# A change to a kernel

A Trainium2 kernel in raw Bass. Each change is traced through the code before it is run; then its result is given, and at the end why.

## The inputs

From the reference program:

~~~python
kernel_name = 'mk_gnn_ffn_d1_gnn_r16_6a6ccc'
~~~

The reference program's inputs, by name, type and shape:

~~~text
x: float32 [3125, 768]
src: int32 [50000]
dst: int32 [50000]
L0_gnn_W0: float32 [768, 768]
L0_gnn_al0: float32 [12, 64]
L0_gnn_ar0: float32 [12, 64]
L0_gnn_b0: float32 [768]
L0_gnn_W1: float32 [768, 768]
L0_gnn_al1: float32 [12, 64]
L0_gnn_ar1: float32 [12, 64]
L0_gnn_b1: float32 [768]
L0_gnn_W2: float32 [768, 768]
L0_gnn_al2: float32 [1, 768]
L0_gnn_ar2: float32 [1, 768]
L0_gnn_b2: float32 [768]
L0_ffn_Wr: float32 [8, 768]
L0_ffn_Wi: float32 [8, 192, 768]
L0_ffn_bi: float32 [8, 192]
L0_ffn_Wo: float32 [8, 768, 192]
L0_ffn_bo: float32 [8, 768]
~~~

## The kernel

This version passes the check below. Parts that the changes do not touch are left out, as marked.

~~~python
from contextlib import ExitStack
import concourse.bass as bass
from concourse import mybir
F32 = mybir.dt.float32
F32R = mybir.dt.float32r
BF16 = mybir.dt.bfloat16
I32 = mybir.dt.int32
U32 = mybir.dt.uint32
U8 = mybir.dt.uint8
ALU = mybir.AluOpType
ACT = mybir.ActivationFunctionType
AX_X = mybir.AxisListType.X
P = 128
N, D = 3125, 768
NE = 50000
NB = -(-N // P)
NPAD = NB * P
LAST = N - (NB - 1) * P
KC = D // P
ET = -(-NE // P)
HEADS = (12, 12, 1)
HMAX = max(HEADS)
G = 5
NBUF = 4
IN_ARENA = 3
ER_LEAD = 3
LOW = 256
FREE = 3
U = G * NBUF
VISITS = ET + NB - 1
V = -(-VISITS // G) * G
NG = V // G
NI = -(-NG // NBUF)
LAST_GROUPS = NG - (NI - 1) * NBUF
ROW = D + HMAX
PITCH = -(-(D + 2 * HMAX) // 64) * 64
SLOT = D + 2 * HMAX
# ... lines 38 to 43 stand in the diff
TOP = 2
LN_IN, LN_ADD, LN_OUT = 5, 5, 3
HELD = 12
NS = (TOP * N + EX * (P - 1)) // P
AHEAD_X = 4
EARLY = 16
K_ORDER = (1, 2, 3, 4, 5, 0)
NO_NODE = -1.0
SLOPE = 0.2
EPS = 1e-5
class Chain:
    def __init__(self, eng, sem):
        self.eng, self.sem, self.base, self.turns = eng, sem, 0, 0
    def link(self, instruction):
        self.mark(instruction)
        self.follow()
    def mark(self, instruction):
        instruction.then_inc(self.sem, 1)
        self.base += 1
    def follow(self):
        self.eng.wait_ge(self.sem, self.base + self.turns)
    def enter(self, turn, per):
        self.start, self.per, self.turns = self.base, per, turn * per
    def leave(self, trips):
        assert self.base - self.start == self.per, (self.base - self.start, self.per)
        self.turns, self.base = 0, self.start + trips * self.per
class Block:
    def __init__(self, c, i=None):
        self.q = c % 2
        self.n = c if i is None else i * 2 + c
        self.turn = c // 2 if i is None else i + c // 2
        self.reuse = i is not None or c >= 2
        self.rows = LAST if i is None and c == NB - 1 else P
        self.fixed = i is None
    def row0(self):
        return self.n * P
def gnn_ffn(nc, x, edges, gnn, ffn, out):
    with ExitStack() as ctx:
        def sb(name, shape, dt=F32):
            return ctx.enter_context(nc.sbuf_tensor(name, shape, dt))
        def sem(name):
            return ctx.enter_context(nc.semaphore(name))
        table = [nc.dram_tensor(f"table{l}", (NPAD, PITCH), F32, kind="Internal").ap()
                 for l, h in enumerate(HEADS)]
        normed = nc.dram_tensor("normed", (NPAD, D), F32, kind="Internal").ap()
        local = nc.dram_tensor("local", (V, P), U8, kind="Internal").ap()
        mixed = [nc.dram_tensor(f"mixed{l}", (NPAD, D), F32, kind="Internal").ap() for l in range(3)]
        PS = ctx.enter_context(nc.psum_tensor("PS", [P, 8, 512], F32))
        with nc.sbuf_tensor("arena_h", [P, 2 * IN_ARENA * G * SLOT], BF16) as arena_h:
            pass
        arena = sb("arena", [P, IN_ARENA * G * SLOT])
        with nc.sbuf_tensor("W_rest_r", [P, 3, KC, D + 2 * HMAX], F32R) as W_rest_r:
            pass
        W = sb("W", [P, 3, KC, D + 2 * HMAX])
        with nc.sbuf_tensor("parts", [P, RING, 2, ROW], F32R) as parts:
            with nc.sbuf_tensor("S_weighted", [P, NBUF, G, P], F32) as S_weighted:
                pass
        with nc.sbuf_tensor("iota_i", [P, V], I32) as iota_i:
            pass
        with nc.sbuf_tensor("xT_rest", [P, 2, D], F32R) as xT_rest:
            with nc.sbuf_tensor("local_rows", [P, 4 * P], BF16) as local_rows:
                below = EX * 2 * 2 * HALF - KC * (D + 2 * HMAX) - 2 * D - 2 * P
                with nc.sbuf_tensor("below_W", [P, below], F32) as below_W:
                    with nc.sbuf_tensor("W_lead", [P, KC, D + 2 * HMAX], F32R) as W_lead:
                        pass
        WoT = sb("WoT", [P, EX, 2, 2, HALF])
# ... lines 110 to 117 left out
        earlier = sb("earlier", [P, P])
# ... lines 119 to 134 left out
        b_of = sb("b_of", [1, NG, 8], I32)
        ends = sb("ends", [1, NB], I32)
        turns = sb("turns", [1, NS], U8)
        erm = sb("erm", [P, NB, 2 * HMAX])
        ert = sb("ert", [P, NB, HMAX])
        erp = sb("erp", [P, NB * 3 * 2 * HMAX], BF16)
        gm = sb("gm", [P, HMAX])
        gmb = sb("gmb", [P, 2, HMAX])
        with nc.sbuf_tensor("place_first", [P, TOP, EARLY, P], BF16) as place_first:
            pass
        S = sb("S", [P, NBUF, G, P], F32R)
        with nc.sbuf_tensor("local_b", [P, NBUF, G * P], U8) as local_b:
            with nc.sbuf_tensor("ST_b", [P, NBUF, G * P], BF16) as ST_b:
                pass
        ST = sb("ST", [P, NBUF, G, P])
        with nc.sbuf_tensor("place_last", [P, TOP, NB - EARLY, P], BF16) as place_last:
            pass
        apart = sb("apart", [P, G, P])
        wt = sb("wt", [P, NBUF, G, HMAX])
        wu = sb("wu", [P, G, 2 * HMAX])
        shift = sb("shift", [P, 1])
        own = sb("own", [P, 1])
        own_code = sb("own_code", [P, 1])
        local_codes = sb("local_codes", [P, 4 * P], U8)
        sums = sb("sums", [P, D])
        den = sb("den", [P, NB, HMAX])
        stats = sb("stats", [P, 2, 16])
        gate = sb("gate", [P, 96])
        def rows_buf(j, q, width=D):
            return arena[:, (2 * j + q) * D:(2 * j + q) * D + width]
        def zr(q, width):
            return arena[:, 12 * D + q * (D + 2 * HMAX):12 * D + q * (D + 2 * HMAX) + width]
        in0, in1, in2, xr, xT, x2 = (lambda q, j=j: rows_buf(j, q) for j in range(6))
        s_const = sem("s_const"); s_cload = sem("s_cload"); s_dst = sem("s_dst")
        s_prep = sem("s_prep"); s_cnt = sem("s_cnt"); s_tk = sem("s_tk"); s_tki = sem("s_tki")
        s_rows_k = sem("s_rows_k"); s_rows_f = sem("s_rows_f"); s_turned = sem("s_turned"); s_tables = sem("s_tables")
        s_w = [sem(f"s_w{l}") for l in range(3)]; s_waug = sem("s_waug"); s_al = sem("s_al"); s_al_next = sem("s_al_next")
        s_bias = sem("s_bias")
        s_last_bias = sem("s_last_bias"); s_bias_added = sem("s_bias_added")
        s_lgT = sem("s_lgT"); s_lgT_rows = sem("s_lgT_rows")
        s_filled = sem("s_filled")
        s_late_places = sem("s_late_places")
        s_base = sem("s_base"); s_x_kept = [sem("s_x_kept0"), sem("s_x_kept1")]
        s_in = [sem("s_in0"), sem("s_in1")]
        s_in_used = sem("s_in_used"); s_stat = sem("s_stat"); s_std = sem("s_std")
        s_rows = sem("s_rows"); s_xTp = sem("s_xTp"); s_xT = sem("s_xT"); s_zp = sem("s_zp"); s_zr = sem("s_zr")
# ... lines 181 to 187 stand in the diff
        s_S = sem("s_S"); s_apart = sem("s_apart"); s_ST = sem("s_ST"); s_er = sem("s_er"); s_pre = sem("s_pre")
        s_exp = sem("s_exp"); s_msg = sem("s_msg"); s_agg = sem("s_agg"); s_acc_free = [sem(f"s_acc_free{l}") for l in range(3)]
        s_sums = sem("s_sums"); s_sums_st = sem("s_sums_st")
        s_router = sem("s_router"); s_summed = sem("s_summed"); s_turnable = sem("s_turnable")
        s_ln_in = [sem(f"s_ln_in{j}") for j in range(LN_IN)]; s_bound = sem("s_bound")
        s_lg = sem("s_lg"); s_kept = [sem(f"s_kept{j}") for j in range(LN_OUT)]
        s_kept_x2 = [sem(f"s_kept_x2{j}") for j in range(LN_IN)]
        s_d = sem("s_d"); s_e = sem("s_e"); s_pairs = sem("s_pairs"); s_ranks = sem("s_ranks")
        s_onehots = sem("s_onehots"); s_slotted = sem("s_slotted"); s_numbered = sem("s_numbered"); s_tokens_p = sem("s_tokens_p"); s_routed = sem("s_routed")
        s_xg = [sem(f"s_xg{n}") for n in range(AHEAD_X)]; s_xgTp = sem("s_xgTp"); s_xgT = sem("s_xgT")
        s_up = sem("s_up"); s_gelu = sem("s_gelu"); s_hTp = sem("s_hTp"); s_hT = sem("s_hT"); s_down = sem("s_down")
        s_bi = sem("s_bi"); s_biased = sem("s_biased")
        s_y = sem("s_y"); s_added = [sem("s_added0"), sem("s_added1")]
        s_spare = sem("s_spare"); s_gated = sem("s_gated"); s_gates_p = sem("s_gates_p"); s_gates = sem("s_gates")
        s_dve = sem("s_dve"); s_acts = sem("s_acts"); s_pool = sem("s_pool"); s_den = sem("s_den"); s_tick_act = sem("s_tick_act"); s_tick_dve = sem("s_tick_dve")
        flat_PS = PS[:, :, :].rearrange("p b n -> p (b n)")
        AHEAD = U
        def sweep_nodes(eng, stages, chain=None, per=0, count=NB, rolled=True, start=0):
            def steps(i, ts):
                for t in ts:
                    for stage, lead in stages:
                        if i is not None or 0 <= t + lead < count:
                            stage(Block(t + lead, i))
            if not rolled:
                steps(None, range(-max(lead for _, lead in stages), count - min(lead for _, lead in stages)))
                return
            steps(None, range(start - max(lead for _, lead in stages), 2))
            trips = (count - 4) // 2
            with eng.Fori(1, 1 + trips) as i:
                if chain:
                    chain.enter(i - 1, per)
                steps(i, (0, 1))
            if chain:
                chain.leave(trips)
            steps(None, range(2 + 2 * trips, count - min(lead for _, lead in stages)))
        def free_again(eng, b, sem, l):
            if b.reuse:
                eng.wait_ge(sem, b.n + (NB * l - 1))
        def W_low(l, k):
            return W_rest_r[:, l, k, 0:z_width(l)]
        def turned_banks(l, q):
            return flat_banks(2 * ((q + min(l, 1)) % 2))
        def z_width(l):
            return D + 2 * HEADS[l]
        def flat_banks(b):
            return PS[:, b:b + 2, :].rearrange("p b n -> p (b n)")
        def sum_width(l):
            return D + max(HEADS[l], 2)
        def table_width(l):
            return D + (2 * HEADS[l] if HEADS[l] > 1 else 1)
        def slot_width(l):
            return D + 2 * HEADS[l]
        def group_rows(l, jj):
            w = slot_width(l)
            if jj < IN_ARENA:
                home = arena[:, jj * G * w:(jj + 1) * G * w]
            else:
                home = W[:, 0, :, :].rearrange("p k n -> p (k n)")[:, 0:G * w]
            return home.rearrange("p (u n) -> p u n", u=G)
        def edge_row(l, at):
            return group_rows(l, at // G)[:, at % G, :]
        def edge_heads(l, jj, n=1):
            return group_rows(l, jj)[:, :, D:D + n * HEADS[l]]
        def group_bank(jj):
            return PS[:, 4 + jj, :]
        def er_of(l, jj):
            return group_bank(jj)[:, 0:G * 2 * HEADS[l]].rearrange("p (g h) -> p g h", g=G)
        def er_parts(jj):
            return group_bank(jj)[:, 0:G * 6].rearrange("p (g h) -> p g h", g=G)
        def columns(jj):
# ... lines 258 to 263 stand in the diff
        def uses(jj):
            return NI if jj < LAST_GROUPS else NI - 1
        def prep(at, n):
            return ST[:, :, :, :].rearrange("p a b c -> p (a b c)")[:, at:at + n]
        def iota_f():
            return prep(0, V)
        def bk_f():
            return prep(V, V)
        def entered():
            return prep(2 * V, V)[0:NB - 1]
        def rows_f():
            return prep(3 * V, 4 * 2 * P)
        def tile_ends():
            return gate[:, 48:56].bitcast(I32)
        def tiles_below():
            return gate[:, 56:56 + NB - 1]
        def ert_flat(l):
            return ert[:, :, :].rearrange("p b h -> p (b h)")[:, 0:NB * HEADS[l]]
        def ln_buf(k):
            return arena[:, k * D:(k + 1) * D]
        def held_sums(b):
            return flat_W[:, bass.ds((b % HELD) * D + W_REST, D)]
        def ln_sum(b):
            return ln_buf(b % LN_IN) if b < NB - HELD else held_sums(b)
        def ln_loaded(b):
            of_buffer = range(b % LN_IN, b + 1, LN_IN)
            return s_ln_in[b % LN_IN], 16 * sum(2 if n < NB - HELD else 1 for n in of_buffer)
        def ln_kept(b):
            return ln_buf(LN_IN + b % LN_ADD)
        def ln_out(b):
            return ln_buf(LN_IN + LN_ADD + b % LN_OUT)
        def ln_xT(b):
            return ln_buf(LN_IN + LN_ADD + LN_OUT + b % 2)
        def ln_banks(b):
            return flat_banks(2 * ((b + 1) % 2))
        def ln_stored(sems, b, count):
            return sems[b % count], 16 * (b // count + 1)
        def f32(t):
            return t.bitcast(F32)
        sizes = dict.fromkeys(("lg", "pairs", "upto", "other", "rank"), NB * EX)
        sizes |= dict.fromkeys(("one", "t"), TOP * NB * EX)
        sizes |= dict.fromkeys(("best", "v0", "v1", "d", "e"), NB)
        sizes |= dict.fromkeys(("place", "slot", "whole", "whole_i", "gates", "low_gates"), TOP * NB)
        sizes |= dict.fromkeys(("rising", "slots", "last_slot", "first_slot", "slots_i", "base"), EX)
        sizes |= dict.fromkeys(("expert", "number", "row", "spare", "spare_number"), NS)
        sizes |= {"not_above": EX * EX, "ended": NS * EX, "real": 2, "own_number": 2}
# ... lines 310 to 348 left out
        def erm_flat(l):
            return erm[:, :, :].rearrange("p b h -> p (b h)")[:, 0:NB * 2 * HEADS[l]]
        block = ctx.enter_context(nc.Block())
        @block.sync
        def _(sp):
# ... lines 354 to 358 left out
            for l, h in enumerate(HEADS):
# ... lines 360 to 438 left out
        def _(pool):
# ... lines 440 to 464 left out
            def store(l):
                def run(b):
                    pool.wait_ge(s_zr, b.n + (NB * l + 1))
                    if HEADS[l] > 1:
# ... lines 469 to 486 left out
            def add_to_tokens(n):
                if n >= 3:
                    changed = nc.values_load_multi_w_load_instructions(
                        turns[0:1, n:n + 1], engines=[mybir.EngineType.Pool], min_val=0, max_val=16,
                        skip_runtime_bounds_check_because="a comparison of two experts, times 16")[1][0]
# ... lines 492 to 534 left out
        def _(act):
# ... lines 536 to 548 left out
            def make_xT(l, banks):
                def xt(b):
                    act.wait_ge(s_xTp, b.n + (NB * l + 1))
                    free_again(act, b, s_zp, l)
                    nc.scalar.activation(xT_lead(b.q), banks(b.q)[:, 0:D], ACT.Copy).then_inc(s_xT, 1)
# ... lines 554 to 559 left out
                def finish_rows(b):
                    if l == 0:
                        std(b, 0)
                    else:
                        act.wait_ge(s_stat, b.n + (NB * l + 1))
                        ac.link(nc.scalar.activation(in1(b.q), in1(b.q), ACT.Exp))
                        nc.scalar.activation(in1(b.q), in1(b.q), ACT.Identity, bias=eps[:, 1:2]).then_inc(s_std, 1)
                return finish_rows
            def lead_of_W(l, ks):
                if l:
                    act.wait_ge(s_waug, KC + l)
                for k in ks:
                    if l == 0:
                        act.wait_ge(s_waug, k + 1)
                    nc.scalar.activation(W_lead[:, k, 0:z_width(l)], W[:, l, k, 0:z_width(l)], ACT.Copy).then_inc(s_W_lead, 1)
            def node_sweep(l):
                xt = make_xT(l, lambda q: turned_banks(l, q))
                finish_rows = make_finish(l)
                def copy_z(b):
                    act.wait_ge(s_zp, b.n + (NB * l + 1))
                    if b.reuse:
                        act.wait_ge(s_stored[b.q], 16 * b.turn + 16 * (NB // 2 + (1 - b.q)) * l)
                    if l == 2 and b.reuse:
                        act.wait_ge(s_x_kept[b.q], 16 * b.turn)
                    free_again(act, b, s_tab, l)
                    nc.scalar.activation(zr(b.q, z_width(l)), flat_banks(4 + 2 * b.q)[:, 0:z_width(l)],
                                         ACT.Copy).then_inc(s_zr, 1)
                if l == 0:
                    lead_of_W(0, range(KC))
                else:
                    lead_of_W(l, K_ORDER[-1:])
                    finish_rows(Block(1))
                stages = [(xt, 1), (finish_rows, 2), (copy_z, 0)]
                sweep_nodes(act, stages, ac if l else None, 2, start=2 if l else 0)
            def edge_sweep(l):
                H = HEADS[l]
                def leading(g, i, jj):
                    for j in range(G):
                        at = jj * G + j
                        if at not in SPLIT[l]:
                            continue
                        n = SPLIT[l].index(at)
                        row = edge_row(l, at)
                        if H > 1:
                            act.wait_ge(s_msg, g * G + (V * l + j + 1))
                        else:
# ... lines 606 to 617 stand in the diff
                        engines=[mybir.EngineType.Activation], min_val=0, max_val=NB,
                        skip_runtime_bounds_check_because="b(k) is a sum of NB - 1 comparisons")[1]
                    with act.If(lo < hi):
                        with act.Fori(lo, hi) as b:
                            close(b)
                def close(b):
                    end = act.value_load(ends[0:1, bass.ds(b, 1)], min_val=0, max_val=V)
                    odd = b % 2
                    at = flat_PS[:, bass.ds(odd * 1024, 1024)].rearrange("p (c n) -> p c n", c=2)
                    total = HALF + max(H, 2)
                    act.wait_ge(s_agg, end + (V * l + AHEAD))
                    act.sem_inc(s_tick_act)
                    nc.scalar.activation(den[:, :, :].rearrange("p b h -> p (b h)")[:, bass.ds(b * H, H)],
                                         at[:, 1, total - H:total], ACT.Copy).then_inc(s_den, 1)
                    act.wait_ge(s_sums_st, b * 16 + 16 * (NB * l + 1))
                    act.sem_inc(s_tick_act)
                    home = held_sums(b) if l == 2 else sums[:, :]
                    nc.scalar.activation(home.rearrange("p (c n) -> p c n", c=2), at[:, :, 0:HALF], ACT.Copy).then_inc(s_sums, 1)
                    act.wait_ge(s_sums, b + (NB * l + 1))
                    act.wait_ge(s_den, b + (NB * l + 1))
                    act.sem_inc(s_tick_act)
                    nc.scalar.activation(at[:, :, 0:total], zeros[:, :].unsqueeze(2).broadcast_to([P, 2, total]),
                                         ACT.Copy).then_inc(s_acc_free[l], 1)
                    act.dma_start(mixed[l][bass.ds(b * P, P), :], home).then_inc(s_sums_st, 16)
                def weights(g, jj):
                    act.wait_ge(s_pre, g + (NG * l + 1))
                    if H > 1:
                        nc.scalar.activation(weights_of(l, jj), wt[:, jj, :, 0:H], ACT.Exp)
                    nc.scalar.activation(edge_heads(l, jj), wt[:, jj, :, 0:H], ACT.Exp).then_inc(s_exp, 1)
                def one_hots(g, jj):
                    act.wait_ge(s_agg, G * g + (V * l + AHEAD - (NBUF - 1) * G))
                    if l or not isinstance(g, int) or g:
                        act.wait_ge(s_S, g + NG * l)
                    for j in range(G):
                        o = nc.scalar.activation(apart[:, j, :], iota_row[:, :], ACT.Abs, scale=-1.0,
                                                 bias=dst_k[:, bass.ds(g * G + j, 1)])
                    o.then_inc(s_apart, 1)
                    act.wait_ge(s_apart, g + (NG * sum(h > 1 for h in HEADS[:l]) + 1))
                    nc.scalar.activation(S[:, jj, :, :], apart[:, :, :], ACT.Relu, scale=-1.0,
                                         bias=ones[:, 0:1]).then_inc(s_S, 1)
                def body(i, last, first=False):
                    groups = LAST_GROUPS if last else NBUF
                    for jj in range(groups):
                        g = NBUF * i + jj
                        leading(g, i, jj)
# ... lines 663 to 685 left out
            def normalise(b):
# ... lines 687 to 690 left out
                nc.scalar.activation(ln_out(b), ln_sum(b), ACT.Identity, scale=stats[:, b % 2, 15:16],
# ... lines 692 to 699 left out
            def turned_rows(b):
# ... lines 701 to 703 left out
                nc.scalar.activation(ln_xT(b), ln_banks(b)[:, 0:D], ACT.Copy).then_inc(s_xT, 1)
            def logits_rows(b):
# ... lines 706 to 708 left out
                nc.scalar.activation(logits_turned(b), ln_banks(b)[0:EX, 7 * P:8 * P], ACT.Copy).then_inc(s_lgT_rows, 1)
# ... lines 710 to 721 left out
            for j in range(TOP):
                act.wait_ge(s_slotted, j + 1)
                nc.scalar.activation(numbers()[:, 1, j], at_slot()[:, j], ACT.Copy,
                                     scale=routing("own_number")[:, 0:1]).then_inc(s_numbered, 1)
# ... lines 726 to 728 left out
            def copy_xT(b):
# ... lines 730 to 732 left out
                nc.scalar.activation(token_xT(b.q), flat_banks(0)[:, 0:D], ACT.Copy).then_inc(s_xgT, 1)
            sweep_nodes(act, [(gelu, 0), (copy_xT, 1)], count=NS)
        @block.tensor
        def _(pe):
# ... lines 737 to 770 left out
            def node_sweep(l):
# ... lines 772 to 794 left out
                H = HEADS[l]
# ... lines 796 to 800 left out
            def edge_sweep(l):
                H = HEADS[l]
                for bank in range(4):
                    nc.tensor.matmul(PS[:, bank, :], zeros_h[:, 0:P], zeros_h[:, :], start=True, stop=True)
                def words_of(g):
                    return nc.values_load_multi_w_load_instructions(
                        b_of[0:1, g:g + 1, 0:G].rearrange("o i j -> o (i j)"), engines=[mybir.EngineType.PE],
                        min_val=0, max_val=LOW * NB,
                        skip_runtime_bounds_check_because="b(k) is a sum of NB - 1 comparisons")[1]
# ... lines 810 to 826 left out
                def add_up(g, j, word):
# ... lines 828 to 834 left out
                    if at in SPLIT[l]:
                        n = SPLIT[l].index(at)
                        pe.wait_ge(s_rest, len(SPLIT[l]) * i + (n + 1 + split_before(l)))
                        onehot = S[:, jj, j, :]
                        rows = [parts[:, n, part, :] for part in range(2)]
# ... lines 840 to 844 left out
                    for c, n in ((0, HALF), (1, sum_width(l) - HALF)):
                        for row in rows:
                            o = nc.tensor.matmul(flat[:, bass.ds(bank + 512 * c, n)], onehot,
                                                 row[:, c * HALF:c * HALF + n], start=False, stop=True, skip_group_check=True)
# ... lines 849 to 931 left out
            def up(b):
                if b.q == 0:
                    experts[:] = nc.values_load_multi_w_load_instructions(
                        expert_at[0:1, bass.ds(b.turn, 1), 0:3].rearrange("o s j -> o (s j)"),
                        engines=[mybir.EngineType.PE], min_val=0, max_val=EX - 1,
                        skip_runtime_bounds_check_because="a sum of EX comparisons, limited to EX - 1")[1]
# ... lines 938 to 946 left out
            def down(b):
# ... lines 948 to 951 left out
                for c in range(2):
                    for j, rows in ((0, FH), (1, FH + 1)):
                        o = nc.tensor.matmul(PS[:, 4 + 2 * b.q + c, 0:HALF], hT(b.q)[0:rows, j * P:(j + 1) * P],
                                             flat[0:rows, bass.ds(e * (2 * D) + (2 * c + j) * HALF, HALF)],
# ... lines 956 to 972 left out
        def _(dve):
# ... lines 974 to 976 left out
            def augment(l, k, j):
                H = HEADS[l]
                link(nc.vector.tensor_tensor(product, W[:, l, k, 0:D], vectors(l, j), ALU.mult))
# ... lines 980 to 992 left out
            link(nc.vector.tensor_scalar(enter, iota_f()[:, 0:NB - 1], float(P), float(P), ALU.mult, ALU.add))
            link(nc.vector.tensor_scalar(visit, iota_row[:, 0:4], float(P), own[:, 0:1], ALU.mult, ALU.add))
            link(nc.vector.tensor_scalar(late, visit[0:tail, 3:4], float(VISITS), 1000.0 * P, ALU.is_ge, ALU.mult))
# ... lines 996 to 1013 left out
            link(nc.vector.tensor_tensor(tile[:, 0:3], visit[:, 0:3], PS[:, 1, 0:3], ALU.subtract))
            link(nc.vector.tensor_tensor(tile[0:tail, 3:4], visit[0:tail, 3:4], PS[0:tail, 1, 3:4], ALU.subtract))
            nc.vector.tensor_scalar(gate[:, 0:3].bitcast(U32), tile[:, 0:3], float(ET - 1), None, ALU.min).then_inc(s_tki, 1)
            nc.vector.tensor_scalar(gate[0:tail, 3:4].bitcast(U32), tile[0:tail, 3:4], float(ET - 1), None, ALU.min).then_inc(s_tki, 1)
            link(nc.vector.tensor_scalar(base[:, 0:3], PS[:, 1, 0:3], float(P), None, ALU.mult))
            link(nc.vector.scalar_tensor_tensor(out=base[0:tail, 3:4], in0=PS[0:tail, 1, 3:4], scalar=float(P), in1=late,
                                                op0=ALU.mult, op1=ALU.add))
# ... lines 1021 to 1029 left out
            link(nc.vector.scalar_tensor_tensor(out=words[:, 0:NG - ER_LEAD], in0=blocks[:, ER_LEAD:], scalar=float(LOW),
                                                in1=words[:, 0:NG - ER_LEAD], op0=ALU.mult, op1=ALU.add))
# ... lines 1032 to 1040 left out
            for c in range(4):
                n = min(P, V - c * P)
                link(nc.vector.tensor_scalar(local_rows[0:n, c * P:(c + 1) * P], rows_f()[0:n, (2 * c + 1) * P:(2 * c + 2) * P],
                                             base[0:n, c:c + 1], -1.0, ALU.subtract, ALU.max))
# ... lines 1045 to 1047 left out
            def tables():
                dve.wait_ge(s_turned, 1)
                link(nc.vector.tensor_copy(src_k[:, :], PS[:, 2, 0:V]))
                link(nc.vector.scalar_tensor_tensor(out=dst_k[:, :], in0=bk_f(), scalar=-float(P), in1=PS[:, 3, 0:V],
                                                    op0=ALU.mult, op1=ALU.add))
# ... lines 1053 to 1070 left out
            def moments(b, rows):
                st = stats[:, b.q, :]
                nc.vector.bn_stats(st[:, 0:6], rows[:, 0:HALF])
                link(nc.vector.bn_stats(st[:, 6:12], rows[:, HALF:D]))
                dve.sem_inc(s_tick_dve)
                nc.vector.bn_aggr(st[:, 12:14], st[:, 0:12]).then_inc(s_stat, 1)
            def normalise(b, rows, k):
# ... lines 1078 to 1080 left out
                link(nc.vector.tensor_scalar(xr(b.q), rows, st[:, 12:13], st[:, 15:16], ALU.subtract, ALU.mult))
            def den_flat(l):
                return den[:, :, :].rearrange("p b h -> p (b h)")[:, 0:NB * HEADS[l]]
            def denominators(l, first=0, last=NB):
                some = den_flat(l)[:, first * HEADS[l]:last * HEADS[l]]
# ... lines 1086 to 1088 left out
            def divided(b, u, l):
                H = HEADS[l]
                u = u.rearrange("p (h d) -> p h d", h=H)
                return nc.vector.tensor_tensor(
                    u, u, den_flat(l)[:, bass.ds(b.n * H, H)].unsqueeze(2).broadcast_to([P, H, D // H]), ALU.mult)
            def rest_of_W(l, ks, done):
                for n, k in enumerate(ks):
                    dve.wait_ge(s_W_lead, KC * l + done + n + 1)
                    nc.vector.tensor_tensor(W_low(l, k), W[:, l, k, 0:z_width(l)], f32(W_lead[:, k, 0:z_width(l)]),
                                            ALU.subtract).then_inc(s_W_rest, 1)
            def node_sweep(l):
                H = HEADS[l]
# ... lines 1101 to 1121 left out
                def end(b):
# ... lines 1123 to 1126 left out
                    if H > 1:
                        link(nc.vector.tensor_scalar(er, el, SLOPE, None, ALU.mult))
                    dve.sem_inc(s_tab, 1)
                def rest_of_rows(b):
                    dve.wait_ge(s_xT, b.n + (NB * l + 1))
                    nc.vector.tensor_tensor(xT_rest[:, b.q, :], turned_banks(l, b.q)[:, 0:D], f32(xT_lead(b.q)),
                                            ALU.subtract).then_inc(s_xT_rest, 1)
# ... lines 1134 to 1159 left out
                nc.vector.tensor_scalar(gmb[0:H, 0, 0:H], ident[0:H, 0:H], gmb[0:H, 1, 0:1], None,
                                        ALU.mult).then_inc(s_diag, 1)
# ... lines 1162 to 1166 left out
                if H > 1:
# ... lines 1168 to 1170 left out
                    link(nc.vector.scalar_tensor_tensor(out=first, in0=first, scalar=SLOPE, in1=first, op0=ALU.mult, op1=ALU.max))
                    link(nc.vector.tensor_scalar(first, first, -1.0, shift[:, 0:1], ALU.mult, ALU.add))
                    link(nc.vector.scalar_tensor_tensor(out=second, in0=ert3, scalar=SLOPE, in1=first, op0=ALU.mult, op1=ALU.add))
                    link(nc.vector.tensor_tensor(first, ert3, first, ALU.add))
                else:
                    link(nc.vector.tensor_copy(first, ert3))
                    link(nc.vector.tensor_tensor(ert3, ert3, highest, ALU.add))
                    link(nc.vector.scalar_tensor_tensor(out=second, in0=ert3, scalar=SLOPE, in1=ert3, op0=ALU.mult, op1=ALU.max))
                part = [erp[:, 0:NB * 6 * H].rearrange("p (b j h) -> p b j h", b=NB, j=3)[:, :, j, :] for j in range(3)]
                link(nc.vector.tensor_copy(part[0], e3))
                link(nc.vector.tensor_tensor(e3, e3, part[0], ALU.subtract))
                link(nc.vector.tensor_copy(part[1], e3))
                nc.vector.tensor_tensor(part[2], e3, part[1], ALU.subtract).then_inc(s_erm, 1)
            def edge_sweep(l):
                H = HEADS[l]
                def turned(g, i, jj):
                    dve.wait_ge(s_lb[jj // 2], 16 * i + 16 * (uses(jj - jj % 2) * l + 1))
                    nc.vector.tensor_scalar(ST_b[:, jj, :], local_b[:, jj, :], own_code[:, 0:1], None,
                                            ALU.is_equal).then_inc(s_ST, 1)
                def exponents(g, i, jj):
                    er = er_of(l, jj)
                    t, u = wt[:, jj, :, 0:H], wu[:, :, 0:H]
                    both = wu[:, :, 2:4]
                    def destination():
                        dve.wait_ge(s_er, g + (NG * l + 1))
                        dc.mark(nc.vector.tensor_reduce(both, er_parts(jj).rearrange("p g (t h) -> p g h t", t=3), AX_X, ALU.add))
                    def logits():
                        dc.follow()
                        for j in range(jj * G, (jj + 1) * G):
                            dve.wait_ge(s_z[j], 16 * i + 16 * (uses(jj) * l + 1))
                        dc.mark(nc.vector.tensor_tensor(u, edge_heads(l, jj), both[:, :, 0:1], ALU.add))
                    def leaky():
                        dc.follow()
                        dc.mark(nc.vector.scalar_tensor_tensor(out=u, in0=u, scalar=SLOPE, in1=u, op0=ALU.mult, op1=ALU.max))
                    def less_bound():
                        dc.follow()
                        dc.mark(nc.vector.tensor_tensor(u, u, both[:, :, 1:2], ALU.subtract))
                    def limit():
                        dc.follow()
                        nc.vector.tensor_scalar(t, u, 0.0, None, ALU.min).then_inc(s_pre, 1)
                    def both_logits():
                        dve.wait_ge(s_er, g + (NG * l + 1))
                        for j in range(jj * G, (jj + 1) * G):
                            dve.wait_ge(s_z[j], 16 * i + 16 * (uses(jj) * l + 1))
                        dc.mark(nc.vector.scalar_tensor_tensor(out=wu[:, :, 0:2 * H], in0=edge_heads(l, jj, 2), scalar=shift[:, 0:1],
                                                               in1=er, op0=ALU.subtract, op1=ALU.add))
                    def higher():
                        dc.follow()
                        nc.vector.tensor_tensor(t, u, wu[:, :, H:2 * H], ALU.max).then_inc(s_pre, 1)
                    if H > 1:
                        return both_logits, higher
                    return destination, logits, leaky, less_bound, limit
                def message(g, i, jj, j):
                    at = jj * G + j
                    row = edge_row(l, at)
                    if H > 1:
                        z = row[:, 0:D].rearrange("p (h d) -> p h d", h=H)
                        a = weights_of(l, jj)[:, j, :].unsqueeze(2).broadcast_to([P, H, D // H])
                        nc.vector.tensor_tensor(z, z, a, ALU.mult).then_inc(s_msg, 1)
                    elif at in SPLIT[l]:
                        nc.vector.tensor_scalar(S[:, jj, j, :], columns(jj), dst_k[:, bass.ds(g * G + j, 1)], None,
                                                ALU.is_equal).then_inc(s_msg, 1)
                        rest(g, i, jj, j)
                    else:
                        nc.vector.tensor_scalar(S_weighted[:, jj, j, :], columns(jj), dst_k[:, bass.ds(g * G + j, 1)],
                                                row[:, D:D + 1], ALU.is_equal, ALU.mult).then_inc(s_msg, 1)
                def rest(g, i, jj, j):
                    at = jj * G + j
                    n = SPLIT[l].index(at)
                    row = edge_row(l, at)
# ... lines 1241 to 1252 stand in the diff
                        dve.wait_ge(s_agg, G * g + (V * l + G))
                    for j in range(G):
                        message(g, i, jj, j)
                        if H > 1 and j >= 2 and jj * G + j - 2 in SPLIT[l]:
                            rest(g, i, jj, j - 2)
                        if j == 1 and turn_next:
                            turned(g + NBUF, i + 1, jj)
                        if steps and H > 1 and 1 <= j <= 2:
                            steps[j - 1]()
                        if steps and H == 1 and j <= 3:
                            steps[j]()
                        if steps and H == 1 and j == 3:
                            steps[4]()
                def body(i, left=NG):
                    for jj in range(min(NBUF, left)):
                        g = NBUF * i + jj
                        more = jj + 1 < left
                        steps = exponents(g + 1, i + (jj + 1) // NBUF, (jj + 1) % NBUF) if more else None
                        weigh(g, i, jj, steps, left > NBUF + jj)
                if H == 1:
                    for jj in range(NBUF):
                        o = nc.vector.tensor_copy(columns(jj), iota_row[:, :])
                    dc.link(o)
                for jj in range(NBUF - 1):
                    turned(jj, 0, jj)
                turned(NBUF - 1, 0, NBUF - 1)
                if H > 1:
                    rest_of_W(l + 1, K_ORDER[:-1], 0)
                if H == 1:
                    for q in range(2):
                        dve.wait_ge(s_stored[q], 16 * (NB // 2 + 1 - q) * (l + 1))
                    for jj in range(2):
                        o = nc.vector.memset(group_rows(l, jj)[:, :, D + 1:D + 2], 1.0)
                    dc.link(o)
                for step in exponents(0, 0, 0):
                    step()
                if H == 1:
                    for q in range(2):
                        dve.wait_ge(s_x_kept[q], 16 * (NB // 2 + 1 - q))
                    for jj in range(2, NBUF):
                        o = nc.vector.memset(group_rows(l, jj)[:, :, D + 1:D + 2], 1.0)
                    dc.link(o)
                body(0)
                with dve.Fori(1, NI - 2) as i:
                    dc.enter(i - 1, (1 if H > 1 else 4) * NBUF)
                    body(i)
                dc.leave(NI - 3)
                body(NI - 2, NBUF + LAST_GROUPS)
                body(NI - 1, LAST_GROUPS)
            for l in range(3):
                node_sweep(l)
                edge_sweep(l)
            def bound(b):
# ... lines 1306 to 1308 left out
                nc.vector.scalar_tensor_tensor(out=st[:, 14:15], in0=st[:, 12:13], scalar=-1.0, in1=st[:, 15:16],
                                               op0=ALU.mult, op1=ALU.mult).then_inc(s_bound, 1)
            def summed(b):
# ... lines 1312 to 1315 left out
                nc.vector.scalar_tensor_tensor(out=u, in0=u, scalar=den_flat(2)[:, b:b + 1], in1=ln_kept(b),
                                               op0=ALU.mult, op1=ALU.add).then_inc(s_summed, 1)
# ... lines 1318 to 1323 left out
                nc.vector.bn_stats(st[:, 0:6], u[:, 0:HALF])
                link(nc.vector.bn_stats(st[:, 6:12], u[:, HALF:D]))
# ... lines 1326 to 1330 left out
            def constants():
                link(ts(rising, iota_row[:, 0:EX], -1.0, float(EX), ALU.mult, ALU.add))
# ... lines 1333 to 1336 left out
                link(ts(spare, iota_row[:, 0:NS], 0.0, own[:, 0:1], ALU.mult, ALU.add))
# ... lines 1338 to 1341 left out
            def choose(b0, b1, choices):
# ... lines 1343 to 1354 left out
                for j in choices:
                    link(reduce(v[j], scores, AX_X, ALU.max))
                    link(tt(t, scores, over_experts(v[j]), ALU.is_equal))
                    link(tt(t, t, ranked, ALU.mult))
                    link(reduce(best, t, AX_X, ALU.max))
                    link(tt(one[:, j], ranked, over_experts(best), ALU.is_equal))
                    if j == 0:
                        link(nc.vector.scalar_tensor_tensor(out=of_blocks(routing("lg")), in0=one[:, 0], scalar=-3.0e38, in1=scores,
                                                            op0=ALU.mult, op1=ALU.add))
# ... lines 1364 to 1366 left out
                if b1 == NB:
                    last = one[:, :, n - 1, :]
                    link(ts(last, last, real, None, ALU.mult))
                tt(of_blocks(routing("pairs")), one[:, 0], one[:, 1], ALU.add).then_inc(s_pairs, 1)
                link(tt(routing("d")[:, b0:b1], v[1], v[0], ALU.subtract))
            def places_of_pairs(b0, b1, part):
                w = (b1 - b0) * EX
                cols = slice(b0 * EX, b1 * EX)
# ... lines 1375 to 1386 left out
                link(tt(rank, upto, PS[:, 5, cols], ALU.subtract))
                link(tt(rank, rank, PS[:, 5, 256 + b0 * EX:256 + b1 * EX], ALU.add))
            def places_in_slots(b0, b1):
                w = (b1 - b0) * EX
                cols = slice(b0 * EX, b1 * EX)
# ... lines 1392 to 1395 left out
                link(tt(t, by_choice("one")[:, :, cols], rank.unsqueeze(1).broadcast_to([P, TOP, w]), ALU.mult))
# ... lines 1397 to 1400 left out
                link(nc.vector.scalar_tensor_tensor(out=place, in0=whole, scalar=-float(P), in1=place, op0=ALU.mult, op1=ALU.add))
# ... lines 1402 to 1435 left out
            link(tt(t, not_above, slots.unsqueeze(1).broadcast_to([P, EX, EX]), ALU.mult))
            link(reduce(last_slot, t, AX_X, ALU.add))
            link(tt(first_slot, last_slot, slots, ALU.subtract))
            t = routing("t").rearrange("p (m e) -> p m e", e=EX)
            link(tt(t, routing("one").rearrange("p (m e) -> p m e", e=EX),
                    first_slot.unsqueeze(1).broadcast_to([P, TOP * NB, EX]), ALU.mult))
# ... lines 1442 to 1448 left out
            for j in range(TOP):
# ... lines 1450 to 1452 left out
                tt(numbers()[:, 0, j], at_slot()[:, j], iota_row[:, 0:NB].unsqueeze(2).broadcast_to(shape),
                   ALU.mult).then_inc(s_onehots, 1)
# ... lines 1455 to 1457 left out
            number, row = routing("number"), routing("row")
            link(ts(number, PS[:, 6, 0:NS], float(P), None, ALU.mult))
# ... lines 1460 to 1469 left out
            link(ts(turns[0:1, 1:NS], ended[:, 0:NS - 1, 0], 16.0, None, ALU.mult))
# ... lines 1471 to 1473 left out
            link(tt(row, number, routing("spare_number"), ALU.subtract))
            link(nc.vector.scalar_tensor_tensor(out=row, in0=number, scalar=0.0, in1=row, op0=ALU.is_gt, op1=ALU.mult))
            tt(target_of[:, :], row, spare, ALU.add).then_inc(s_gates, 1)
# ... lines 1477 to 1481 left out
            link(tt(gates[:, 1], routing("e"), gates[:, 0], ALU.mult))
            link(nc.vector.tensor_copy(parts_of_gate[0], gates))
            link(tt(low_gates, gates, parts_of_gate[0], ALU.subtract))
            link(nc.vector.tensor_copy(parts_of_gate[1], low_gates))
            link(tt(parts_of_gate[2], low_gates, parts_of_gate[1], ALU.subtract))
            gates_bank = PS[:, 5, 0:3 * TOP * NB].rearrange("p (w j b) -> p w j b", w=3, j=TOP)
            link(nc.vector.tensor_copy(gates_bank, gate_parts()))
            for j in range(TOP):
                shape = [P, 3, NB, NS]
                tt(at_gate()[:, :, j], at_slot()[:, j].unsqueeze(1).broadcast_to(shape),
                   gates_bank[:, :, j].unsqueeze(3).broadcast_to(shape), ALU.mult).then_inc(s_gated, 1)
# ... lines 1493 to 1499 left out
            def copy_y(b):
# ... lines 1501 to 1505 left out
                nc.vector.tensor_scalar(zr(b.q, D).rearrange("p (c d) -> p c d", c=2),
                                        PS[:, 4 + 2 * b.q:6 + 2 * b.q, 0:HALF], gate_of[:, bass.ds(b.n, 1)], None,
                                        ALU.mult).then_inc(s_y, 1)
# ... lines 1509 to 1514 left out
            def add_bias(b):
                if b.q == 0:
                    owners[:] = nc.values_load_multi_w_load_instructions(
                        expert_at[0:1, bass.ds(b.turn, 1), 1:3].rearrange("o s j -> o (s j)"),
                        engines=[mybir.EngineType.DVE], min_val=0, max_val=EX - 1,
                        skip_runtime_bounds_check_because="a sum of EX comparisons, limited to EX - 1")[1]
# ... lines 1521 to 1529 left out
def kernel(**inputs):
# ... lines 1531 to 1535 left out
    def laid_out(name):
# ... lines 1537 to 1547 left out
        if name == "L0_ffn_Wo":
            a = a.reshape(EX, 2, HALF, 2, FH).transpose(4, 0, 1, 3, 2)
# ... lines 1550 to 1560 left out
~~~

## The check

Each version is built for the chip and then run in the instruction-level simulator with its race detector on. The run must end, and the outputs must be finite and agree with the reference within bounds. A version can fail by a data race, a semaphore race, a deadlock, NaN or inf, wrong values, a read of memory that it has not written, or a refusal by the build. The simulator fills memory that was never written with NaN and refuses most reads of bytes that still belong to an earlier tile.

## Change 1, to the kernel above

~~~diff
--- before.py
+++ after.py
@@ -38,6 +38,7 @@
 HALF = D // 2
 SPLIT = ((2, 7, 10, 12, 17), (2, 7, 10, 12, 17), (1, 4, 7, 11, 14, 17))
 RING = 6
+HIGH_AT = 316
 EX, FF = 8, 192
 F = EX * FF
 FH = FF // 2
@@ -181,7 +182,7 @@
         s_tab = sem("s_tab"); s_stored = [sem("s_stored0"), sem("s_stored1")]
         s_W_lead = sem("s_W_lead"); s_W_rest = sem("s_W_rest"); s_xT_rest = sem("s_xT_rest")
         s_gmT = sem("s_gmT"); s_diag = sem("s_diag"); s_gmB = sem("s_gmB"); s_erm = sem("s_erm")
-        s_leading = sem("s_leading"); s_rest = sem("s_rest"); s_ones = sem("s_ones")
+        s_leading = sem("s_leading"); s_rest = sem("s_rest"); s_high = sem("s_high"); s_ones = sem("s_ones")
         s_tick = sem("s_tick")
         s_z = [sem(f"s_z{j}") for j in range(U)]
         s_dl = sem("s_dl"); s_local = sem("s_local"); s_lb = [sem(f"s_lb{j}") for j in range(NBUF // 2)]
@@ -258,6 +259,11 @@
             return group_bank(jj)[:, P:2 * P]
         def weights_of(l, jj):
             return group_bank(jj)[:, 2 * P:2 * P + G * HEADS[l]].rearrange("p (g h) -> p g h", g=G)
+        def high_copy(l):
+            w = (D + HEADS[l] if HEADS[l] > 1 else D) // 4
+            return PS[:, 4:8, HIGH_AT:HIGH_AT + w]
+        def four(a):
+            return a.rearrange("p (c n) -> p c n", c=4)
         def split_before(l):
             left_out = [sum(at >= LAST_GROUPS * G for at in x) for x in SPLIT[:l]]
             return NI * sum(len(x) for x in SPLIT[:l]) - sum(left_out)
@@ -606,12 +612,19 @@
                             act.wait_ge(s_exp, g + (NG * l + 1))
                         act.wait_ge(s_agg, U * i + (V * l + at + 1))
                         if H > 1:
-                            nc.scalar.activation(parts[:, n, 0, 0:D + H], row[:, 0:D + H], ACT.Copy).then_inc(s_leading, 1)
+                            wide = D + H
+                            nc.scalar.activation(parts[:, n, 0, 0:wide], row[:, 0:wide], ACT.Copy).then_inc(s_high, 1)
                         else:
                             weight = row[:, D:D + 1]
                             nc.scalar.activation(parts[:, n, 0, D:D + 2], weight.broadcast_to([P, 2]), ACT.Copy)
+                            wide = D
                             nc.scalar.activation(parts[:, n, 0, 0:D], row[:, 0:D], ACT.Copy,
-                                                 scale=weight).then_inc(s_leading, 1)
+                                                 scale=weight).then_inc(s_high, 1)
+                        splits = len(SPLIT[l]) * i + (n + split_before(l))
+                        act.wait_ge(s_high, splits + 1)
+                        if l or n or not isinstance(i, int) or i:
+                            act.wait_ge(s_rest, splits)
+                        nc.scalar.activation(high_copy(l), four(f32(parts[:, n, 0, 0:wide])), ACT.Copy).then_inc(s_leading, 1)
                 def close_blocks(g):
                     lo, hi = nc.values_load_multi_w_load_instructions(
                         b_g[0:1, bass.ds(g, 1), 0:2].rearrange("o g j -> o (g j)"),
@@ -1241,12 +1254,12 @@
                     dve.wait_ge(s_leading, len(SPLIT[l]) * i + (n + 1 + split_before(l)))
                     high, low = (parts[:, n, part, :] for part in range(2))
                     if H > 1:
-                        nc.vector.tensor_tensor(low[:, 0:D + H], row[:, 0:D + H], f32(high[:, 0:D + H]), ALU.subtract).then_inc(s_rest, 1)
+                        nc.vector.tensor_tensor(four(low[:, 0:D + H]), four(row[:, 0:D + H]), high_copy(l), ALU.subtract).then_inc(s_rest, 1)
                     else:
                         weight = row[:, D:D + 1]
                         nc.vector.tensor_tensor(low[:, D:D + 2], weight.broadcast_to([P, 2]), f32(high[:, D:D + 2]), ALU.subtract)
-                        nc.vector.scalar_tensor_tensor(out=low[:, 0:D], in0=row[:, 0:D], scalar=weight,
-                                                       in1=f32(high[:, 0:D]), op0=ALU.mult, op1=ALU.subtract).then_inc(s_rest, 1)
+                        nc.vector.scalar_tensor_tensor(out=four(low[:, 0:D]), in0=four(row[:, 0:D]), scalar=weight,
+                                                       in1=high_copy(l), op0=ALU.mult, op1=ALU.subtract).then_inc(s_rest, 1)
                 def weigh(g, i, jj, steps, turn_next):
                     dve.wait_ge(s_exp, g + (NG * l + 1))
                     if H == 1:
~~~

### Trace

1. The hunks in order.
- Constants: `HIGH_AT = 316`, a PSUM column.
- Semaphores: `s_high` is added.
- Helpers: `high_copy(l)` is `PS[:, 4:8, 316:316+w]`, four banks at once, with w = 780/4 = 195 for H = 12 and 768/4 = 192 for H = 1. `four` splits a row into four runs.
- ACT `leading`: the copy into `parts[:, n, 0]` now increments `s_high`. Waits on `s_high` and `s_rest` follow, then a new ACT copy writes `high_copy(l)` and increments `s_leading`.
- DVE `rest`: the main subtraction takes `high_copy(l)` from PSUM instead of `parts` part 0 from SBUF, in four runs.

2. Shapes and bytes. `er_of` occupies columns 0 to G*2*12 = 120, `columns` 128 to 256, and `weights_of` 256 to 256+60 = 316. `high_copy` takes 316 to 511 (H = 12) or 316 to 508 (H = 1). The bank has 512 words, so the new area is byte-disjoint from its neighbours and inside each bank. `four(row[:, 0:780])` is [P,4,195] and `four(row[:, 0:768])` is [P,4,192], matching both sides.

3. Operand legality. The ACT write to PSUM is fp32, which the Trainium skill's PSUM page allows. The DVE instruction takes `row` from SBUF and one PSUM tensor, within the limit of one PSUM input; `weight` is an SBUF scalar. The later access-pattern dimension steps 512 words along the same partition into the next bank, which that page reports as measured for VectorE and ScalarE. No refusal follows.

4. Are the counters right? V = 415, NG = 83, NI = 21 and LAST_GROUPS = 3. In layer 0, trips 0 to 19 make five splits each, and trip 20 makes four because 17 is not below 15; the total is 104. `split_before(1)` = 21*5 - 1 = 104. The first copy of layer 0 has splits = 0: it waits `s_high` ≥ 1 and skips `s_rest`. The next has splits = 1: it waits `s_high` ≥ 2 and `s_rest` ≥ 1. In a middle trip i = 10, n = 3 gives splits = 53: `s_high` ≥ 54, `s_rest` ≥ 53. The last of layer 0 has splits = 103. `s_high` gets one increment per split, `s_rest` one per `rest`. These agree.

5. Is the single PSUM copy overwritten too early? `act.wait_ge(s_rest, splits)` holds until every previous subtraction has completed, and `rest` waits for `s_leading` at splits+1. Write-after-read and read-after-write on the new bytes are both closed. The read of `parts` by the new ACT copy is closed by `act.wait_ge(s_high, splits + 1)`.

6. Can the new wait on `s_rest` deadlock? For H = 12, group 2 has splits 10 and 12 (j = 0 and 2). ACT does n = 2 after message 0, then for n = 3 waits message 2 and `s_rest` of n = 2. DVE issues `rest(…, j - 2)` for j = 0 right after message 2, and its `s_leading` increment is already issued on ACT. No cycle. The split at 7 is finished by DVE at j = 4 of group 1, before group 2. For H = 1, splits 1 and 4 are in group 0: DVE calls `rest` directly after its message, and ACT's n = 1 waits for `rest` of n = 0, which needs only n = 0's `s_leading`. No cycle in the printed lines. The rest of ACT's `body` is left out.

7. Who else uses banks 4 to 7 while ACT writes the copy? Take l = 0, g = 0, at = 2. ACT waits `act.wait_ge(s_msg, g * G + (V * l + j + 1))`, that is `s_msg` ≥ 3, meaning message 2 is done. It copies the row to `parts`, then writes `PS[:, 4:8, 316:511]`, bank 4 included. DVE after message 2 issues message 3, `nc.vector.tensor_tensor(z, z, a, ALU.mult)`, where `a` is `weights_of(0, 0)`, `PS[:, 4, 256:316]`. Then it issues message 4, which reads the same bank, and only then `rest` for j = 2, which waits for `s_leading`.

8. Does anything order messages 3 and 4 against the ACT write? Message 3 has no wait on `s_leading` or `s_high`. ACT waits for `s_msg` ≥ 3, not 4 or 5, and for `s_rest` of earlier splits only. The first printed DVE wait tied to this ACT copy is inside `rest`, after message 4. So DVE reads of bank 4 and an ACT write to bank 4 are unordered, on the same 128 partitions and therefore the same quadrants.

9. Do disjoint columns rescue it? The Trainium skill on PSUM says that different engines on one bank × quadrant at the same time raise `PSUM_COLLISION`, even with disjoint columns, and that the rule is to guard by bank × quadrant and not by address. The 316 boundary closes only the byte overlap. The times are also close: by the skill's rates, the SBUF copy in ACT takes under a microsecond, while messages 3 and 4 are each 768-element fp32 products, so the ACT PSUM write is likely to fall within them.

10. Was the previous edge sweep bank-disciplined? In bank 4+jj the DVE exponent read precedes `s_pre`, the ACT write of `weights_of` waits for `s_pre`, and DVE messages wait for `s_exp`. Each printed ACT/DVE hand-over in a bank is ordered. The former `leading` and `rest` for the split row used only SBUF. The change introduces the first ACT write that crosses all four group banks.

11. Other engines and banks. During group 0 the DVE steps for group 1 read `er_of(l, 1)` in bank 5, at j = 1 and 2. At the next split (at = 7, g = 1) the same pattern repeats: ACT writes banks 4 to 7 while message 3 of g = 1 reads bank 5. For H = 1, ACT's `leading` waits only for `s_exp`, so its write can meet earlier DVE messages reading `columns(jj)`. PE writes later groups' `er` values into these banks with a lead of `ER_LEAD = 3`; its waits are left out, but ACT's copy waits on nothing that names those writes beyond `s_agg`.

12. Values. `high_copy` is the same fp32 view of the rounded leading part, so the subtraction is numerically unchanged if the accesses do not collide. Every element read was written just before, under `s_leading`. Neither NaN nor wrong values follow from the counts.

13. Weighing. The counts, shapes, operands and deadlock checks close. What remains is met at the first split of layer 0: an ACT write to banks 4 to 7 with DVE message reads of bank 4 unordered against it, and likewise at later splits. The forecast is a data race of the PSUM-bank kind. The remaining doubt is whether the detector judges by bank or only by bytes; by bytes the new area is clean.

Verdict before the run: it fails with a data race (chance of passing: 30 in 100).

### Result

The version failed with a data race.

~~~text
PsumBankConflict: PSUM bank conflict (core 0): Activation WRITE(PS) and the earlier DVE READ(PS) both use PSUM bank 4, partitions 0-31, and nothing orders them: the earlier instruction is DVE instruction #376 and engine Activation is only synchronized with DVE instructions through #373.
Prior Instruction I-70389 : DVE TensorTensor out=[dt.float32@arena_set+3168:[[11880, 128], [1, 768]]] in=[dt.float32@arena_set+3168:[[11880, 128], [1, 768]], dt.float32@PS_set+2352:[[4096, 128], [1, 12], [0, 64]]] op=AluOpType.mult  update:S[s_msg]++1
Current Instruction I-6843 : ACT Activation wait:S[s_high]>=1 out=[dt.float32@PS_set+2364:[[4096, 128], [512, 4], [1, 195]]] in=[dt.float32@parts_set:[[9360, 128], [1, 780]], 0, 1, 0] func=ActivationFunctionType.Copy  update:S[s_leading]++1
~~~

## Trying a fix

Steps 7 and 8 found it. DVE #376 reads `weights_of(0, 0)` at 2352 = 2048 + 304, bank 4, column 304, head sums for j = 4; ACT's copy starts at 2364, column 316, yet is synchronized only through #373. Step 11 adds PE's likely unordered `er` writes. Waits on DVE alone therefore would not make four banks safe. The repair should use only the banks of g and g+1, after DVE has read `er` of g+1, delay ACT until the last message before `rest`, and hold ACT until `rest` ends.

~~~diff
--- before.py
+++ after.py
@@ -39,5 +39,5 @@
 SPLIT = ((2, 7, 10, 12, 17), (2, 7, 10, 12, 17), (1, 4, 7, 11, 14, 17))
 RING = 6
-HIGH_AT = 316
+HIGH_AT = 0
 EX, FF = 8, 192
 F = EX * FF
@@ -257,12 +257,13 @@
             return group_bank(jj)[:, 0:G * 6].rearrange("p (g h) -> p g h", g=G)
         def columns(jj):
-            return group_bank(jj)[:, P:2 * P]
+            return group_bank(jj)[:, 3 * P:4 * P]
         def weights_of(l, jj):
-            return group_bank(jj)[:, 2 * P:2 * P + G * HEADS[l]].rearrange("p (g h) -> p g h", g=G)
-        def high_copy(l):
-            w = (D + HEADS[l] if HEADS[l] > 1 else D) // 4
-            return PS[:, 4:8, HIGH_AT:HIGH_AT + w]
-        def four(a):
-            return a.rearrange("p (c n) -> p c n", c=4)
+            return group_bank(jj)[:, 448:448 + G * HEADS[l]].rearrange("p (g h) -> p g h", g=G)
+        def high_width(l):
+            return (D + HEADS[l] if HEADS[l] > 1 else D) // 2
+        def high_copy(l, jj, c):
+            return group_bank((jj + c) % NBUF)[:, HIGH_AT:HIGH_AT + high_width(l)]
+        def half_row(l, c):
+            return slice(c * high_width(l), (c + 1) * high_width(l))
         def split_before(l):
             left_out = [sum(at >= LAST_GROUPS * G for at in x) for x in SPLIT[:l]]
@@ -623,7 +624,9 @@
                         splits = len(SPLIT[l]) * i + (n + split_before(l))
                         act.wait_ge(s_high, splits + 1)
-                        if l or n or not isinstance(i, int) or i:
-                            act.wait_ge(s_rest, splits)
-                        nc.scalar.activation(high_copy(l), four(f32(parts[:, n, 0, 0:wide])), ACT.Copy).then_inc(s_leading, 1)
+                        act.wait_ge(s_msg, g * G + (V * l + j + (3 if H > 1 else 1)))
+                        for c in range(2):
+                            o = nc.scalar.activation(high_copy(l, jj, c), f32(parts[:, n, 0, half_row(l, c)]), ACT.Copy)
+                        o.then_inc(s_leading, 1)
+                        act.wait_ge(s_rest, splits + 1)
                 def close_blocks(g):
                     lo, hi = nc.values_load_multi_w_load_instructions(
@@ -1255,10 +1258,14 @@
                     high, low = (parts[:, n, part, :] for part in range(2))
                     if H > 1:
-                        nc.vector.tensor_tensor(four(low[:, 0:D + H]), four(row[:, 0:D + H]), high_copy(l), ALU.subtract).then_inc(s_rest, 1)
+                        for c in range(2):
+                            o = nc.vector.tensor_tensor(low[:, half_row(l, c)], row[:, half_row(l, c)], high_copy(l, jj, c), ALU.subtract)
+                        o.then_inc(s_rest, 1)
                     else:
                         weight = row[:, D:D + 1]
                         nc.vector.tensor_tensor(low[:, D:D + 2], weight.broadcast_to([P, 2]), f32(high[:, D:D + 2]), ALU.subtract)
-                        nc.vector.scalar_tensor_tensor(out=four(low[:, 0:D]), in0=four(row[:, 0:D]), scalar=weight,
-                                                       in1=high_copy(l), op0=ALU.mult, op1=ALU.subtract).then_inc(s_rest, 1)
+                        for c in range(2):
+                            o = nc.vector.scalar_tensor_tensor(out=low[:, half_row(l, c)], in0=row[:, half_row(l, c)], scalar=weight,
+                                                               in1=high_copy(l, jj, c), op0=ALU.mult, op1=ALU.subtract)
+                        o.then_inc(s_rest, 1)
                 def weigh(g, i, jj, steps, turn_next):
                     dve.wait_ge(s_exp, g + (NG * l + 1))
~~~

Columns 0 to 390 clear `weights_of` at 448 to 508; 0 to 384 clear `columns` at 384 to 512. By the awaited message DVE has read `er` of g+1, and its next PSUM access follows `s_leading`. The closing `s_rest` wait keeps ACT's next weights out. PE likely reaches these banks again only after the split's `add_up`. Left-out order in PE and in ACT's `body` is the main risk; a deadlock is less likely, since `rest` needs only `s_leading`. Chance of passing: 72 in 100.

The patched version passed the check.

The run confirms that the patched version builds and passes; it was not run on a chip. The patch cures the fault by ordering the copy both ways. It gives up the four-bank single copy and any ACT work beside a `rest`. No run tested the moved columns or the closing `s_rest` wait alone. "head sums" is false: `weights_of` holds `ACT.Exp` results, weights per head. PE's order, and so the case against four banks, was a guess at left-out lines.

## Why change 1 failed

The deciding rule, stated by the Trainium skill's PSUM page and by the message, is that two engines need an order per bank and quadrant; disjoint columns do not help. Before the change `leading` and `rest` moved the split row through SBUF only, and the printed ACT/DVE hand-overs inside a group's bank went through `s_pre` and `s_exp`, so no ACT write met a DVE `message` there.

The skill page measured such pairs raising `PSUM_COLLISION` and colliding reads mostly returning wrong data, so on a chip accesses that overlap in time can raise that error and give wrong values (not run).

The trace in hindsight. The forecast was right. Steps 7 to 9 decided it. Step 11 is false twice. "read `er_of(l, 1)` in bank 5, at j = 1 and 2": only `both_logits`, at j = 1, reads it, while `higher` reads only `wu` and writes `wt`. "waits only for `s_exp`": `leading` also waits for `s_agg`, and the new copy for `s_high` and `s_rest`. Step 3 names the wrong page: the access-pattern step of one PSUM bank is described in full, with its measurements, on the SBUF page. The doubt in step 13, bank or bytes, is settled as bank. The rest of ACT's `body` (step 6) and PE's waits (step 11) are left out, so step 11's suspicion about PE was neither shown nor refuted by the runs; the patched version keeps the copy but confines it to two banks.

To carry over. When a change adds a PSUM write from ScalarE in columns beside data that VectorE reads, check that it is ordered, one way or the other, against every VectorE or TensorE access to each touched bank and quadrant, since disjoint columns give no protection.
